# A change to a kernel

A Trainium2 kernel in raw Bass for eight cores. Each change is traced through the code before it is run; then its result is given, and at the end why.

## The inputs

From the reference program:

~~~python
kernel_name = 'mk_metaformer_d1_conv_nchw384_0df0a3'
~~~

The reference program's inputs, by name, type and shape, before any split over the cores:

~~~text
x: float32 [8, 384, 32, 32]
L0_conv_qkv_w: float32 [384, 1152]
L0_conv_qkv_b: float32 [1152]
L0_conv_proj_w: float32 [384, 384]
L0_conv_proj_b: float32 [384]
L0_conv_mlp_w1: float32 [2, 192]
L0_conv_mlp_b1: float32 [192]
L0_conv_mlp_w2: float32 [192, 8]
L0_conv_mlp_b2: float32 [8]
L0_ffn_W1: float32 [1536, 384]
L0_ffn_b1: float32 [1536]
L0_ffn_W2: float32 [384, 1536]
L0_ffn_b2: float32 [384]
~~~

## The kernel

This version passes the check below. Parts that the changes do not touch are left out, as marked.

~~~python
from contextlib import ExitStack
import concourse.bass as bass
from concourse import mybir
F32 = mybir.dt.float32
F16 = mybir.dt.float16
ALU = mybir.AluOpType
ACT = mybir.ActivationFunctionType
AX_X = mybir.AxisListType.X
P = 128
B, C, HT, WD = 8, 384, 32, 32
CORES = B
N = HT * WD
KC = C // P
HEADS = 8
D = C // HEADS
PAIRS = HEADS // 2
SEAT = P // 2
NT = N // P
RT = P // WD
HALF = N // 2
HT2 = NT // 2
MLP = max(32, C // 2)
MH = MLP // 2
FF = 4 * C
FK = FF // P
QB, QEPS = 128.0, 1e-5
CLIP = QB - QEPS
GROUPS = 5
FB = (B // GROUPS) * GROUPS
G1, G2 = FF // GROUPS, C // GROUPS
# ... lines 31 to 39 stand in the diff
QBUF = PAIRS
KEEP = 6
Z = 5
UNITS = 2 * PAIRS
QH, QL, KH, KL = range(4)
FOLD = C // 2
# ... lines 46 to 48 left out
LOTS = [[(0, r + n, c) for n in range(LOT)] for r in range(0, FK, LOT) for c in range(KC)]
LOTS += [[(1, r, c + n) for n in range(LOT // KC) for r in range(KC)] for c in range(0, FK, LOT // KC)]
SIGNS = (FK, FF // HALF * KC)
LOTS1 = sum(lot[0][0] == 0 for lot in LOTS)
LAST = UNITS - 1
# ... lines 54 to 93 left out
    sign1.4 e6.6 sign1.5 sign1.6 sign1.7 sign1.8 split e6.7 s7.1 sums6 e7.2 e7.0 lot6 parts5 e7.1 s7.4 e7.3 parts6
    e7.5 e7.4 lot7 lot8 square1.0.0 e7.6 square1.0.1 square1.0.2 e7.7 lot9 sums7 lot10 lot11 var1.0 parts7 high1.0.0
    high1.0.1 high1.0.2 fa0.0 fa1.0 square1.1.0 square1.1.1 fa2.0 square1.1.2 fa3.0 fa4.0 var1.1 fa5.0 fa6.0 fa7.0
    high1.1.0 high1.1.1 high1.1.2 fa8.0 fa9.0 fa10.0 fa11.0 fa0.1 fa1.1 fa2.1 fa3.1 fa4.1 fa5.1 fa6.1 fa7.1 fa8.1
    fa9.1 fa10.1 fa11.1""")
# ... lines 99 to 105 stand in the diff
PV_AT = {tuple(at): n for n, at in enumerate(at for kind, *at in PE_ORDER if kind == "pv")}
OUTS = [(m, f) for f in range(2) for m in range(KC)]
SHARED_OUTS = (2,)
OWN_OUTS = (0, 1, 3, 4, 5)
FINISH = (("above", 0), ("above", 1), ("both", 2), ("above", 3), ("above", 4), ("above", 5), ("below", 0), ("below", 1),
          ("below", 3), ("below", 4), ("below", 5))
PIECES = [(m, f, slice(f * HALF, (f + 1) * HALF)) for m, f in OUTS[:-1]]
PIECES += [(KC - 1, 1, slice(HALF + n * HALF // 2, HALF + (n + 1) * HALF // 2)) for n in range(2)]
# ... lines 114 to 120 stand in the diff
        if step[0] not in WITH_TILE:
            continue
        small = step in (("ot", LAST), ("rb", LAST)) or step[0] in ("mean", "var", "rstd") and step[1:] == (1, 1)
        slot = RING + count[1] % 2 if small else count[0] % RING
        places[("qk", *step[1:]) if step[0] == "qkh" else step] = (slot, uses[slot])
        uses[slot] += 1
        count[small] += 1
    return places
PLACE = ring_places()
def metaformer(nc, x, qkv_w, qkv_b, proj_w, proj_b, mlp_w1, mlp_b1, mlp_w2, mlp_b2, W1, b1, W2, b2, live_in, out):
    x_v = x.rearrange("(k p) h w -> p k (h w)", p=P)
    out_v = out.rearrange("(k p) h w -> p k (h w)", p=P)
    tab = nc.dram_tensor("tab", (HEADS, PTS), F32, kind="Internal").ap()
    es = ExitStack()
    def sbuf(name, shape, dt=F32):
        return es.enter_context(nc.sbuf_tensor(name, shape, dt))
    def sem(name):
        return es.enter_context(nc.semaphore(name))
    with es:
        program(nc, sbuf, sem, es, x_v, out_v, tab, qkv_w, qkv_b, proj_w, proj_b, mlp_w1, mlp_b1, mlp_w2, mlp_b2,
                W1, b1, W2, b2, live_in)
def program(nc, sbuf, sem, es, x_v, out_v, tab, qkv_w, qkv_b, proj_w, proj_b, mlp_w1, mlp_b1, mlp_w2, mlp_b2,
            W1, b1, W2, b2, live_in):
    ident, mean_w = (sbuf(n, [P, P]) for n in ("ident", "mean_w"))
    idh = sbuf("idh", [P, P], F16)
    pick = sbuf("pick", [P, 2])
    eps = sbuf("eps", [P, 2])
    t = sbuf("t", [P, KC, N])
    xn = sbuf("xn", [P, 2, KC, N], F16)
    bias = sbuf("bias", [P, 2, 2, ROW])
    room = sbuf("room", [P, 7680])
    qk = sbuf("qk", [P, QBUF, 4, N], F16)
    v = sbuf("v", [P, NT, HEADS, SEAT])
    zp = sbuf("zp", [P, Z, 2, HALF])
    xo = sbuf("xo", [P, PAIRS, N])
    quot = sbuf("quot", [P, HALF])
    bv = quot[:, 0:C]
    std, rstd = (sbuf(n, [P, NT]) for n in ("std", "rstd"))
# ... lines 159 to 168 stand in the diff
    mask = [sbuf(f"mask{i}", [P, rows[i], GROUPS]) for i in range(2)]
    prod = [sbuf(f"prod{i}", [P, rows[i], GROUPS]) for i in range(2)]
    part = sbuf("part", [P, FK, FOLD_TO])
    rs, rm, live = ([sbuf(f"{n}{i}", [P, rows[i]]) for i in range(2)] for n in ("rs", "rm", "live"))
    gs, gm = ([sbuf(f"{n}{i}", [P, GROUPS]) for i in range(2)] for n in ("gs", "gm"))
    def f16(flat, cols):
        return flat.bitcast(F16).rearrange("p (k n) -> p k n", n=cols)
    QKC = 2 * HEADS * SEAT
    WC = QKC + C
    wh = f16(room[:, 0:KC * WC // 2], WC)
    wl = f16(room[:, KC * WC // 2:KC * WC], WC)
    wtmp = room[:, KC * WC:KC * (WC + 3 * C)].rearrange("p (k n) -> p k n", n=3 * C)
    raw_cols, cols = FK * C, (C, FF)
    raw = [room[:, 0:raw_cols].rearrange("p (k n) -> p k n", n=n) for n in cols]
    sg = [xn[:, :, :, :].rearrange("p s k n -> p (s k n)")[:, 0:raw_cols].rearrange("p (k n) -> p k n", n=n)
          for n in cols]
    w1t = f16(room[:, raw_cols:raw_cols + KC * FF // 2], FF)
    wph, wpl = (f16(room[:, n * PAIRS * C // 2:(n + 1) * PAIRS * C // 2], C) for n in range(2))
    w2t = f16(room[:, PAIRS * C:PAIRS * C + FK * C // 2], C)
    made = bias[:, 1, :, :].rearrange("p h n -> p (h n)")
# ... lines 189 to 191 left out
    CH = 2 * HALF
    HID = 6
    hid = [(made[0:MH, c * CH:(c + 1) * CH] if c < HID else v_flat[0:MH, (c - HID) * CH:(c - HID + 1) * CH])
           .rearrange("p (a n) -> p a n", a=2) for c in range(TCH)]
    pre = [qk_flat[0:MH, c * CH:(c + 1) * CH].rearrange("p (a y x) -> p a y x", a=2, x=PITCH) for c in range(TCH)]
    tab_s = zp_flat[:, 4 * N:4 * N + 2 * HALF].rearrange("p (r n) -> p r n", r=2)
    small = made[:, HID * CH:]
    steps_y, at_y, at_x = (small[0:MH, 2 * PITCH * n:2 * PITCH * (n + 1)] for n in range(3))
    at_y, at_x = (a.rearrange("p (a n) -> p a n", a=2) for a in (at_y, at_x))
    small = small[:, 6 * PITCH:]
    w1c = small[0:MH, 0:4].rearrange("p (k a) -> p k a", a=2)
# ... lines 203 to 208 stand in the diff
    xc = [xo[:, 0:KC, :], qk_flat[:, 0:KC * N].rearrange("p (k n) -> p k n", n=N)]
    sq = [zp_flat[:, 0:KC * N].rearrange("p (k n) -> p k n", n=N),
          qk_flat[:, KC * N:2 * KC * N].rearrange("p (k n) -> p k n", n=N)]
    xs = [[zp_flat[:, KC * N + f * HALF:KC * N + (f + 1) * HALF] for f in range(2)],
          [room[:, PAIRS * C + FK * C // 2:raw_cols][:, 0:HALF]] * 2]
    fold = xn[:, :, :, :].rearrange("p s k n -> p (s k n)").bitcast(F32)[:, raw_cols // 2:raw_cols // 2 + BLOCK * FOLD]\
        .rearrange("p (k n) -> p k n", n=FOLD)
    y = bias[:, :, :, :].rearrange("p s h n -> p (s h n)")[:, 0:FK * N].rearrange("p (f k n) -> p k f n", f=2, n=HALF)
    y2 = xo
    NV = NT * HEADS * SEAT // HALF
    h = [(v_flat[:, n * HALF:(n + 1) * HALF] if n < NV else qk_flat[:, (n - NV) * HALF:(n - NV + 1) * HALF])
         .bitcast(F16).rearrange("p (s n) -> p s n", s=2) for n in range(2 * FK)]
    ring = [es.enter_context(nc.psum_tensor(f"ring{i}", [P, 2 * HALF], F32)) for i in range(RING)]
    acc = es.enter_context(nc.psum_tensor("acc", [P, 2, HALF], F32))
# ... lines 223 to 230 stand in the diff
             "t_ready", "xo_high", "xo_low", "qkb_pads", "bv_in",
             "max0", "max1", "am0", "am1", "link0", "link1",
             "s_ready0", "s_ready1", "bound", "g_ready", "hh_ready", "hl_ready", "clipped", "out_ready", "scaled",
             "shared_clipped", "shared_out", "y_part", "fb_done", "y2_ready",
             "out_done")
    S = {n: sem("s_" + n) for n in names}
    x_in = [sem(f"x_in{k}") for k in range(KC)]
    pre_ready = [sem(f"pre_ready{i}") for i in range(2)]
    raw_in = [sem(f"raw_in{i}") for i in range(2)]
    bias_in = [sem(f"bias_in{p}") for p in range(PAIRS)]
    max_in = [sem(f"max_in{i}") for i in range(2)]
    def taken(eng, tile):
        slot, c = PLACE[tile]
        eng.wait_ge(free[slot], c + 1)
        if slot >= RING and c == 0:
            eng.wait_ge(S["osb_ready"], UNITS - 1 + slot - RING)
        return tiles[slot], ready[slot]
    def filled(eng, tile):
        slot, c = PLACE[tile]
        eng.wait_ge(ready[slot], c + 1)
        return tiles[slot], free[slot]
    def read(eng, tile):
        slot, c = PLACE[tile]
        eng.wait_ge(free[slot], c + 2)
    def backwards(a):
        return bass.AP(a.tensor, a.offset + a.shape[1] - 1, [list(a.ap[0]), [-1, a.shape[1]]])
    def half(f):
        return slice(f * HALF, (f + 1) * HALF)
    def unit(u):
        return u // 2, u % 2
    def seat(hh):
        return slice(hh * SEAT, (hh + 1) * SEAT)
    def rows_of(a, at, heads, lines):
        dims = [list(d) for d in a.ap]
        return bass.AP(a.tensor, a.offset + at, [*dims[:heads], [PITCH, lines], [1, WD]])
    def image(a, heads=1):
        return a.rearrange("p (h y x) -> p h y x", h=heads, x=WD) if heads > 1 else \
            a.rearrange("p (y x) -> p y x", x=WD)
    def score_bias(u, j):
        p, f = unit(u)
        return rows_of(bias[:, p % 2, :, :], (RT * j + (HT // 2) * (1 - f)) * PITCH, 2, HT // 2)
    def max_bias(u, hh, i):
        p, f = unit(u)
        return rows_of(bias[:, p % 2, hh, :], (HT - RT - RT * (HT2 * f + i)) * PITCH, 1, HT)
    PARTS = [(k, a) for a in (0, QKC) for k in range(KC)]
    def weight_views(k, a):
        if a == 0:
            return (wtmp[:, k, 0:2 * C].rearrange("p (b d) -> p b d", d=D),
                    *(w[:, k, 0:QKC].rearrange("p (b d) -> p b d", d=SEAT)[:, :, 0:D] for w in (wh, wl)))
        return wtmp[:, k, 2 * C:], wh[:, k, a:], wl[:, k, a:]
    def remainder(eng, ops, ln, f, k, done):
        n = (2 * ln + f) * KC + k
        eng.wait_ge(S["xh_ready"], n + 1)
        ops.tensor_tensor(xn[:, 1, k, half(f)], xc[ln][:, k, half(f)], xn[:, 0, k, half(f)], ALU.subtract)\
            .then_inc(S[done], 1)
    FOLDS = FK // BLOCK * 5
    whole = [MH, 2, TDY, PITCH]
    def pre_chunk(eng, ops, c):
        eng.wait_ge(S["coord"], 7)
        ops.tensor_tensor(pre[c], at_y[:, :, c * TDY:(c + 1) * TDY].unsqueeze(3).to_broadcast(whole),
                          at_x.unsqueeze(2).to_broadcast(whole), ALU.add).then_inc(pre_ready[c % 2], 1)
    def probs(u, j):
        return zp[:, (u * NT + j) % Z, :, :]
    def lines(a):
        return a.rearrange("p h (y x) -> p h y x", x=WD)
    def probs_free(eng, u, j):
        n = u * NT + j
        if n >= Z:
            eng.wait_ge(S["pv_done"], PV_AT[divmod(n - Z, NT)] + 1)
# ... lines 300 to 307 stand in the diff
            if i < 2:
                if i == 1:
                    sp.wait_ge(S["signs"], FK)
                else:
# ... lines 312 to 318 stand in the diff
                sp.dma_start(wp[SEAT * hh:SEAT * hh + D, :, :],
                             proj_w.rearrange("(p t d) n -> t d p n", t=2, d=D)[hh]).then_inc(S["wp_in"], 16)
        with nc.allow_non_contiguous_dma(reason="biases by partition"):
            for k in range(2):
                sp.dma_start(w1c[:, k, :], mlp_w1[k].rearrange("(a p) -> p a", a=2)).then_inc(S["mlp_in"], 16)
            sp.dma_start(b1c, mlp_b1.rearrange("(a p) -> p a", a=2)).then_inc(S["mlp_in"], 16)
            for k in range(KC):
                sp.dma_start(t[:, k, :], x_v[:, k, :]).then_inc(x_in[k], 16)
            sp.wait_ge(S["pads"], 2)
            sp.dma_start(w2p[:, :, 0:HEADS], mlp_w2.rearrange("(a p) n -> p a n", a=2)).then_inc(S["mlp2_in"], 16)
            for c in range(RT):
                sp.dma_start(b2c[c * 32:c * 32 + HEADS, :], mlp_b2.rearrange("(p a) -> p a", a=1))\
# ... lines 331 to 340 stand in the diff
            for c in range(RT):
                sp.dma_start(tab.rearrange("h (r c n) -> c h r n", r=2, c=RT)[c], tab_s[c * 32:c * 32 + HEADS, :, :])\
# ... lines 343 to 354 stand in the diff
                if (u, j) not in POOLED:
                    read(sp, ("s", u, j))
            sp.wait_ge(S["pool_added"], sum(at <= (u, NT - 1) for at in POOLED))
            load_bias(sp, p, range(RT))
# ... lines 359 to 363 left out
        for i, n in enumerate(OWN_OUTS):
            m, f = OUTS[n]
            sp.wait_ge(S["out_ready"], i + 1)
            sp.dma_start(out_v[:, m, half(f)], t[:, m, half(f)]).then_inc(S["out_done"], 16)
        sp.wait_ge(S["out_done"], 16 * 2 * KC)
    @block.gpsimd
    def _(pool):
        nc.gpsimd.iota(steps_y[:, 0:PITCH], [[-1, PITCH]], base=HT - 1, channel_multiplier=0,
                       allow_small_or_imprecise_dtypes=True).then_inc(S["iotas"], 1)
        nc.gpsimd.memset(w2p, 0.0).then_inc(S["pads"], 1)
        nc.gpsimd.memset(b2c, 0.0).then_inc(S["pads"], 1)
# ... lines 375 to 381 stand in the diff
            if n:
                pool.wait_ge(S["masks"], n)
            nc.gpsimd.affine_select(out=tile, in_=tile, compare_op=op, fill=fill, base=base, pattern=pattern,
                                    channel_multiplier=step).then_inc(S["masks"], 1)
            n += 1
        def clear(tile, value=0.0):
            nonlocal n
            nc.gpsimd.memset(tile, value).then_inc(S["masks"], 1)
            n += 1
        clear(ident[:, :])
        shape(ident[:, :], 0, [[-1, P]], 1)
        clear(pick[:, :])
        shape(pick[:, :], -D, [[-SEAT, 2]], 1)
        clear(qkb_cs[:, :])
        for hh in range(2):
            shape(qkb_cs[:, PAIRS:], -D - SEAT * hh, [[0, PAIRS]], 1, CS)
        for c in range(1, TCH, 2):
            pre_chunk(pool, nc.gpsimd, c)
        for s, (k, a) in enumerate(PARTS):
# ... lines 401 to 403 left out
            pool.wait_ge(S["lifted"], 1 + s // KC)
            src, high, rest = weight_views(k, a)
            nc.gpsimd.tensor_tensor(rest, src, high, ALU.subtract).then_inc(S["wl_ready"], 1)
        pool.wait_ge(S["tab_made"], TCH)
        nc.gpsimd.memset(v[:, :, :, D:], 1.0).then_inc(S["ones"], 1)
        for i, g in enumerate((G1, G2)):
            clear(mask[i][:, :, :], 1.0)
            for base, mult in ((0, 1), (g - 1, -1)):
                shape(mask[i][:, :, :], base, [[mult * P, rows[i]], [-mult * g, GROUPS]], mult, 0.0, ALU.is_ge)
# ... lines 413 to 419 stand in the diff
                if n == FOLD_TO and i and not block:
                    pool.wait_ge(S["gsums"], 1)
                if folds:
                    pool.wait_ge(S["folded"], folds)
                to = fold[:, :, 0:n] if n > FOLD_TO else part[:, at, :]
                nc.gpsimd.tensor_tensor(to, src[:, :, 0:n], src[:, :, n:2 * n], ALU.add).then_inc(S["folded"], 1)
                src, n, folds = fold, n // 2, folds + 1
        def clear_pads():
            for j in range(NT):
                if (3, j) not in POOLED:
                    read(pool, ("s", 3, j))
# ... lines 431 to 434 left out
        def quotients_rest(u):
            p, f = unit(u)
            pool.wait_ge(S["xo_high"], u + 1)
            nc.gpsimd.tensor_tensor(xo_parts[:, p, f, 1, :], quot[:, :], xo_parts[:, p, f, 0, :], ALU.subtract)\
# ... lines 439 to 445 stand in the diff
            remainder(pool, nc.gpsimd, ln, f, k, "xl_pool")
        does = {"pads": clear_pads, "split": split_rest, "parts": quotients_rest, "s": add_bias, "fold": fold_rows,
                "rest": rest}
        for kind, *at in POOL_ORDER:
            does[kind](*at)
        for i, n in enumerate(SHARED_OUTS):
            m, f = OUTS[n]
            pool.wait_ge(S["shared_clipped"], len(SHARED_OUTS))
            nc.gpsimd.tensor_tensor(t[:, m, half(f)], t[:, m, half(f)], y2[:, m, half(f)], ALU.add)\
                .then_inc(S["shared_out"], 1)
    @block.tensor
    def _(pe):
        def table_chunk(c):
            pe.wait_ge(S["hid_ready"], c + 1)
            g = 32 * (c % RT)
            for a in range(2):
# ... lines 462 to 467 stand in the diff
            nc.tensor.matmul(buf[:, 0:HALF], mean_w[:, :], xs[ln][f], start=True, stop=True).then_inc(done, 1)
        def variances(ln, f):
            buf, done = taken(pe, ("var", ln, f))
            pe.wait_ge(S["sqs_ready"], (2 * ln + f + 1) * (KC - 1))
# ... lines 472 to 475 left out
        def spread_rstd(ln, f):
            buf, done = taken(pe, ("rstd", ln, f))
            pe.wait_ge(S["rstd_ready"], 2 * ln + f + 1)
            for i in range(HT2):
                c = f * HT2 + i
                last = nc.tensor.matmul(buf[:, i * P:(i + 1) * P], rstd[:, c:c + 1].to_broadcast([P, P]), ident[:, :],
# ... lines 482 to 487 left out
        def project_qk(s, p, f):
            buf, done = taken(pe, ("qk", s, p)) if f == 0 else (tiles[PLACE["qk", s, p][0]], ready[PLACE["qk", s, p][0]])
            at = (s * PAIRS + p) * P
            for n, (w, x_s, k) in enumerate(terms):
                if (s, p) == (0, 0) and n < KC:
                    pe.wait_ge(S["xh_ready"], f * KC + k + 1)
                elif (s, p, f) == (0, 0, 0) and n < 2 * KC:
                    pe.wait_ge(S["wl_ready"], k + 1)
# ... lines 496 to 505 left out
        def project_v(n2):
            buf, done = taken(pe, ("v", n2))
            if n2 == 0:
                pe.wait_ge(S["wl_ready"], 2 * KC)
                pe.wait_ge(S["xh_ready"], 2 * KC)
                normalised(0, 1)
            for e in range(2):
                at = (2 * n2 + e) * P
                for n, (w, s, k) in enumerate(terms):
                    last = nc.tensor.matmul(buf[:, e * HALF:e * HALF + C], xn[:, s, k, at:at + P], w[:, k, QKC:WC],
                                            start=n == 0, stop=n == len(terms) - 1)
            last.then_inc(done, 1)
        def max_scores(u, n):
            p, f = unit(u)
            i, hh = divmod(n, 2)
            if n == 0:
                pe.wait_ge(S["qh_ready"], 2 * (p + 1))
            buf, done = taken(pe, ("m", u, n))
# ... lines 524 to 528 left out
        def turn_maxima(u):
            buf, done = taken(pe, ("ct", u))
            read(pe, ("m", u, NT - 1))
            nc.tensor.transpose(buf[0:2 * HT2, 0:P], cm[:, u % 2, :], ident[:, :]).then_inc(done, 1)
# ... lines 533 to 544 left out
        def values(u, j):
# ... lines 546 to 548 left out
            if first:
                if u == 0:
                    pe.wait_ge(S["ones"], 1)
                    pe.wait_ge(S["tab_ready"], 2)
# ... lines 553 to 567 left out
        def spread_sums(u):
            buf, done = taken(pe, ("rb", u))
            read(pe, ("ot", u)) if u == LAST else pe.wait_ge(S["rc_ready"], u + 1)
# ... lines 571 to 580 left out
        def turn_lot(q):
            buf, done = taken(pe, ("lot", q))
            i = LOTS[q][0][0]
            if q in (0, LOTS1):
                pe.wait_ge(S["idh_ready"], 1)
                pe.wait_ge(S["signs"], sum(SIGNS[:i + 1]))
# ... lines 587 to 590 left out
        def project_out(step, m, f, pairs):
            buf, done = taken(pe, (step, m, f))
# ... lines 593 to 600 left out
        def project_most(m, f):
            project_out("pa", m, f, range(PAIRS - 1))
        def project_last(m, f):
            project_out("pb", m, f, range(PAIRS - 1, PAIRS))
        def first_layer(o, f):
            buf, done = taken(pe, ("fa", o, f))
            if o == f == 0:
                read(pe, ("lot", LOTS1 - 1))
# ... lines 609 to 617 left out
        def spread_max(s):
            buf, done = taken(pe, ("gam", s))
            pe.wait_ge(S[f"am{s}"], 1)
            nc.tensor.matmul(buf[:, 0:P], am1[:, s:s + 1].to_broadcast([P, P]), ident[:, :], start=True, stop=True)\
                .then_inc(done, 1)
        def second_layer(pieces):
            bufs = []
            for n in pieces:
                m, f, at = PIECES[n]
                if f == 0:
                    buf, done = taken(pe, ("fb", m))
                else:
                    buf, done = tiles[PLACE["fb", m][0]], S["fb_done"]
                if n == len(PIECES) - 1:
                    read(pe, ("fb", m))
                bufs.append((m, f, at, buf[:, bank_of(n)], done))
            for k in range(FK):
                for s in range(2):
                    pe.wait_ge(S[("hh_ready", "hl_ready")[s]], bufs[0][1] * FK + k + 1)
                    for m, f, at, buf, done in bufs:
                        src = h[f * FK + k][:, s, at.start - f * HALF:at.stop - f * HALF]
                        last = nc.tensor.matmul(buf, w2t[:, k, m * P:(m + 1) * P], src,
                                                start=k == 0 and s == 0, stop=k == FK - 1 and s == 1)
                        if k == FK - 1 and s == 1:
                            last.then_inc(done, 1)
        def keep_clock(n):
            for _ in range(n):
                nc.tensor.matmul(acc[:, 0, 0:P], mean_w[:, :], mean_w[:, :], start=True, stop=True)
        pe.wait_ge(S["consts"], 3)
# ... lines 647 to 652 stand in the diff
            variances(0, f)
        pe.wait_ge(S["masks"], 4)
        for f in range(2):
            spread_rstd(0, f)
        does = {"qkh": project_first, "qk": project_second, "v": project_v, "m": max_scores, "ct": turn_maxima, "s": scores, "pv": values,
                "ot": turn_sums, "rb": spread_sums, "gsum": group_sums, "lot": turn_lot, "pa": project_most,
                "pb": project_last, "fa": first_layer, "mean": means, "var": variances, "rstd": spread_rstd}
# ... lines 660 to 670 left out
    def _(act):
        def square(ln, f, k):
            if k < KC - 1:
                act.wait_ge(S["xc_ready"], (2 * ln + f) * (KC - 1) + k + 1)
            else:
                read(act, ("mean", ln, f))
            nc.scalar.activation(sq[ln][:, k, half(f)], xc[ln][:, k, half(f)], ACT.Square).then_inc(S["sq_ready"], 1)
        def deviation(ln, f):
            buf, done = filled(act, ("var", ln, f))
            nc.scalar.activation(std[:, f * HT2:(f + 1) * HT2], buf[:, 0:HT2], ACT.Sqrt, bias=eps[:, ln:ln + 1])\
                .then_inc(done, 1)
        def high_part(ln, f, k):
            if ln == 1 and k == 0:
                filled(act, ("lot", len(LOTS) - 1))
            if k < KC - 1:
                act.wait_ge(S["xn_ready"], (2 * ln + f) * (KC - 1) + k + 1)
            else:
                read(act, ("rstd", ln, f))
            nc.scalar.activation(xn[:, 0, k, half(f)], xc[ln][:, k, half(f)], ACT.Copy).then_inc(S["xh_ready"], 1)
        def qk_high(s, p):
# ... lines 691 to 697 stand in the diff
            buf, done = filled(act, ("ct", u))
            if u >= 2:
                act.wait_ge(max_in[u % 2], 32 * (u // 2))
            nc.scalar.activation(ct[:, u % 2, :], buf[0:2 * HT2, 0:P], ACT.Copy, scale=-1.0 / CS).then_inc(done, 1)
            p, f = unit(u)
            read(act, ("ct", u))
            for hh in range(2):
                act.dma_start(qk[SEAT * hh + D:SEAT * hh + D + 1, p, QH, half(1 - f)],
                              ct[hh * HT2:(hh + 1) * HT2, u % 2, :]).then_inc(max_in[u % 2], 16)
        def scores_out(u, j):
            buf, done = filled(act, ("s", u, j))
            probs_free(act, u, j)
            nc.scalar.activation(probs(u, j), buf[:, :].rearrange("p (h n) -> p h n", h=2), ACT.Copy).then_inc(done, 1)
        def exponentials(u, j):
            if (u, j) in POOLED:
                act.wait_ge(S["pool_added"], POOLED.index((u, j)) + 1)
            else:
                read(act, ("s", u, j))
            nc.scalar.activation(probs(u, j), probs(u, j), ACT.Exp, scale=SCALE).then_inc(S["p_ready"], 1)
        def products_out(u):
# ... lines 718 to 720 left out
            if u < LAST:
# ... lines 722 to 724 left out
                for hh in range(2):
                    row = xo[SEAT * hh + D:SEAT * hh + D + 1, p, half(f)]
                    act.dma_start(sums[:, hh, :], row.rearrange("o (t i) -> o t i", i=HT2)).then_inc(S["sums_in"], 16)
        def quotients_high(u):
            p, f = unit(u)
# ... lines 730 to 736 stand in the diff
        def split_weights():
            act.wait_ge(S["wp_lifted"], 1)
            act.wait_ge(S["signs"], sum(SIGNS))
            nc.scalar.activation(wph, wp, ACT.Copy).then_inc(S["wp_high"], 1)
        def take_signs(i, n):
            act.wait_ge(S["chain"], 5 * (i + 1))
            if i == 1 and n == 0:
                filled(act, ("lot", LOTS1 - 1))
            r, part = divmod(n, SIGNS[i] // rows[i])
            at = slice(None) if i == 0 else half(part)
            nc.scalar.activation(sg[i][:, r, at], raw[i][:, r, at], ACT.Sign, bias=rm[i][:, r:r + 1],
                                 scale=live[i][:, r:r + 1]).then_inc(S["signs"], 1)
        def lot_out(q):
            buf, done = filled(act, ("lot", q))
# ... lines 751 to 754 left out
        def first_out(o, f):
            buf, done = filled(act, ("fa", o, f))
            if o == 0:
                for j in range(NT):
# ... lines 759 to 766 stand in the diff
                nc.scalar.activation(y[:, o, f, at], buf[:, at], ACT.Identity, bias=b1s[:, o:o + 1])\
                    .then_inc(done if n == parts - 1 else S["y_part"], 1)
        def second_out(n):
            m, f, at = PIECES[n]
            if f == 0:
                buf, done = filled(act, ("fb", m))
            else:
                buf, done = tiles[PLACE["fb", m][0]], S["y2_ready"]
                act.wait_ge(S["fb_done"], n - KC + 1)
            nc.scalar.activation(y2[:, m, at], buf[:, bank_of(n)], ACT.Identity, bias=b2s[:, m:m + 1]).then_inc(done, 1)
        for s in free:
            act.sem_inc(s, 1)
        def high_weights(parts):
            for k, a in parts:
                src, high, _ = weight_views(k, a)
                nc.scalar.activation(high, src, ACT.Copy, scale=WS).then_inc(S["wh_ready"], 1)
        for c in range(TCH):
            act.wait_ge(pre_ready[c % 2], c // 2 + 1)
            nc.scalar.activation(hid[c], pre[c].rearrange("p a y x -> p a (y x)"), ACT.Gelu).then_inc(S["hid_ready"], 1)
# ... lines 786 to 788 left out
        act.wait_ge(S["tab_out"], 16 * RT)
        load_bias(act, 0, range(RT // 2, RT))
        act.wait_ge(S["wqkv_in"], 16)
# ... lines 792 to 798 left out
        act.wait_ge(S["masks"], 2)
        nc.scalar.activation(idh[:, :], ident[:, :], ACT.Copy).then_inc(S["idh_ready"], 1)
        does = {"qk": qk_high, "ct": maxima_out, "s": scores_out, "e": exponentials, "sums": products_out,
                "sign": take_signs, "lot": lot_out, "fa": first_out, "square": square, "var": deviation,
# ... lines 803 to 806 left out
        for f in range(2):
            for k in range(FK):
# ... lines 809 to 821 left out
    def _(dve):
        def channel_sum(ln, f):
            for k in range(KC):
                dve.wait_ge(x_in[k], 16) if ln == 0 else read(dve, ("pb", k, f))
                if k > 0:
# ... lines 827 to 829 left out
                    nc.vector.tensor_tensor(xs[ln][f], t[:, 0, half(f)] if k == 1 else xs[ln][f], t[:, k, half(f)],
                                            ALU.add).then_inc(S["xs_ready"], 1)
        def centred(ln, f, k):
            buf, done = filled(dve, ("mean", ln, f))
            nc.vector.tensor_tensor(xc[ln][:, k, half(f)], t[:, k, half(f)], buf[:, 0:HALF], ALU.subtract)\
                .then_inc(S["xc_ready"] if k < KC - 1 else done, 1)
        def square_sum(ln, f):
            for k in range(1, KC):
# ... lines 838 to 841 left out
                nc.vector.tensor_tensor(sq[ln][:, 0, half(f)], sq[ln][:, 0, half(f)], sq[ln][:, k, half(f)], ALU.add)\
                    .then_inc(S["sqs_ready"], 1)
        def inverse(ln, f):
            read(dve, ("var", ln, f))
            at = slice(f * HT2, (f + 1) * HT2)
            nc.vector.reciprocal(rstd[:, at], std[:, at]).then_inc(S["rstd_ready"], 1)
        def normalise(ln, f, k):
            buf, done = filled(dve, ("rstd", ln, f))
            nc.vector.tensor_tensor(xc[ln][:, k, half(f)], xc[ln][:, k, half(f)], buf[:, 0:HALF], ALU.mult)\
# ... lines 851 to 853 left out
        def qk_rest(s, p):
            buf, done = filled(dve, ("qk", s, p))
            c = s * PAIRS + p
            dve.wait_ge(S["qh_ready"], 2 * p + s + 1)
            nc.vector.scalar_tensor_tensor(out=qk[:, p, KL if s else QL, :],
                                           in0=buf[:, :] if s else backwards(buf[:, :]), scalar=qkb[:, c:c + 1],
                                           in1=qk[:, p, KH if s else QH, :], op0=ALU.add, op1=ALU.subtract)\
                .then_inc(done, 1)
        def v_out(n2):
            buf, done = filled(dve, ("v", n2))
            if n2 == 0:
                dve.wait_ge(S["bv_in"], 16)
            for e in range(2):
                last = nc.vector.scalar_tensor_tensor(out=v[:, 2 * n2 + e, :, 0:D],
                                                      in0=buf[:, e * HALF:e * HALF + C].rearrange("p (h d) -> p h d", d=D),
                                                      scalar=1.0 / WS, in1=bv.rearrange("p (h d) -> p h d", d=D),
                                                      op0=ALU.mult, op1=ALU.add)
            last.then_inc(done, 1)
        def row_max(u, n):
# ... lines 873 to 879 stand in the diff
                                           scalar=-3.0e38, op0=ALU.add, op1=ALU.max,
                                           accum_out=cm[:, u % 2, to:to + 1]).then_inc(done, 1)
        def add_bias(u, j):
            buf, done = filled(dve, ("s", u, j))
            probs_free(dve, u, j)
            nc.vector.tensor_tensor(lines(probs(u, j)), image(buf[:, :], 2), score_bias(u, j), ALU.add)\
                .then_inc(done, 1)
        def divide(u):
            p, f = unit(u)
            buf, done = filled(dve, ("rb", u))
            if u:
                dve.wait_ge(S["xo_low"], u)
            nc.vector.tensor_tensor(quot[:, :], xo[:, p, half(f)], buf[:, 0:HALF], ALU.mult).then_inc(done, 1)
        def inverse_sums(u):
# ... lines 894 to 897 left out
            buf, done = filled(dve, ("ot", u))
# ... lines 899 to 905 left out
        def row_sums(i):
            shape = [P, rows[i], GROUPS]
            dve.wait_ge(S["folded"], FOLDS * (i + 1))
            dve.wait_ge(S["masks"], 7 + 3 * (i + 1))
            link(nc.vector.tensor_reduce(out=rs[i][:, :], in_=part[:, :, :].rearrange("p (k b) n -> p k (b n)", k=rows[i]),
                                         axis=AX_X, op=ALU.add))
            link(nc.vector.tensor_tensor(prod[i][:, :, :], mask[i][:, :, :],
                                         rs[i][:, :].unsqueeze(2).to_broadcast(shape), ALU.mult))
            nc.vector.tensor_reduce(out=gs[i][:, :], in_=prod[i][:, :, :].rearrange("p k g -> p g k"), axis=AX_X,
                                    op=ALU.add).then_inc(S["gsums"], 1)
            link(nc.vector.tensor_reduce(out=live[i][:, :], in_=mask[i][:, :, :], axis=AX_X, op=ALU.add))
        def group_means(i):
            g, shape = (G1, G2)[i], [P, rows[i], GROUPS]
            buf, done = filled(dve, ("gsum", i))
            nc.vector.tensor_scalar(gm[i][:, :], buf[:, 0:GROUPS], -float(C) / (g * cols[i]), None, ALU.mult)\
                .then_inc(done, 1)
            read(dve, ("gsum", i))
            link(nc.vector.tensor_tensor(prod[i][:, :, :], mask[i][:, :, :],
                                         gm[i][:, :].unsqueeze(1).to_broadcast(shape), ALU.mult))
            link(nc.vector.tensor_reduce(out=rm[i][:, :], in_=prod[i][:, :, :], axis=AX_X, op=ALU.add))
        def residual(step, m, f):
            buf, done = filled(dve, (step, m, f))
            if step == "pa" and m == 0:
                dve.wait_ge(S["t_ready"], KC)
            if step == "pb":
                read(dve, ("pa", m, f))
            nc.vector.scalar_tensor_tensor(out=t[:, m, half(f)], in0=buf[:, 0:HALF], scalar=1.0 / WS,
                                           in1=t[:, m, half(f)], op0=ALU.mult, op1=ALU.add).then_inc(done, 1)
# ... lines 934 to 940 left out
        def scale_of(s, n):
# ... lines 942 to 944 left out
            buf, done = filled(dve, ("gam", s))
            nc.vector.tensor_reduce(out=gam[:, s:s + 1], in_=buf[:, 0:P], axis=AX_X, op=ALU.max).then_inc(done, 1)
            read(dve, ("gam", s))
            nc.vector.tensor_scalar(ge[:, s:s + 1], gam[:, s:s + 1], QEPS, 1.0 / QB, ALU.add, ALU.mult)\
# ... lines 949 to 951 left out
        def first_max(o, f):
            if (o, f) == (FK - 1, 1):
                dve.wait_ge(S["y_part"], 1)
                largest(y[:, o, f, 0:HALF // 2], 0, f * FK + o)
                read(dve, ("fa", o, f))
                largest(y[:, o, f, HALF // 2:], 0, f * FK + o + 1)
                return
            read(dve, ("fa", o, f))
            largest(y[:, o, f, :], 0, f * FK + o)
        def hidden(k, f):
            n = f * FK + k
            dve.wait_ge(S["g_ready"], n + 1)
            nc.vector.tensor_scalar(h[n][:, 0, :], y[:, k, f, :], CLIP, None, ALU.min).then_inc(S["hh_ready"], 1)
            dve.wait_ge(S["hh_ready"], n + 1)
            nc.vector.scalar_tensor_tensor(out=h[n][:, 1, :], in0=y[:, k, f, :], scalar=CLIP,
                                           in1=h[n][:, 0, :], op0=ALU.min, op1=ALU.subtract)\
                .then_inc(S["hl_ready"], 1)
        for w in (wh, wl):
            nc.vector.memset(w[:, :, 0:QKC].rearrange("p k (b d) -> p k b d", d=SEAT)[:, :, :, D:], 0.0)\
                .then_inc(S["coord"], 1)
        dve.wait_ge(S["iotas"], 1)
        nc.vector.tensor_scalar(steps_y[:, PITCH:], steps_y[:, 0:PITCH], 1.0 / (HT - 1), None, ALU.mult)\
            .then_inc(S["coord"], 1)
        dve.wait_ge(S["coord"], 3)
        dve.wait_ge(S["mlp_in"], 48)
        for a in range(2):
            nc.vector.tensor_scalar(at_y[:, a, :], steps_y[:, PITCH:], w1c[:, 0, a:a + 1], b1c[:, a:a + 1],
                                    ALU.mult, ALU.add).then_inc(S["coord"], 1)
            nc.vector.tensor_scalar(at_x[:, a, :], steps_y[:, PITCH:], w1c[:, 1, a:a + 1], None, ALU.mult)\
                .then_inc(S["coord"], 1)
        def lift(columns, parts):
            dve.wait_ge(S["wh_ready"], parts)
            nc.vector.tensor_scalar(wtmp[:, :, columns], wtmp[:, :, columns], WS, None, ALU.mult).then_inc(S["lifted"], 1)
        def table_out(r):
            dve.wait_ge(S["tab_made"], RT * (r + 1))
            nc.vector.tensor_scalar(tab_s[:, r, :], acc[:, r, :], b2c, 1.0 / SCALE, ALU.add, ALU.mult)\
                .then_inc(S["tab_ready"], 1)
# ... lines 989 to 992 left out
        dve.wait_ge(S["mlp2_in"], 16 * (RT + 1))
        for r in range(2):
            table_out(r)
        for f in range(2):
            for k in range(KC):
                centred(0, f, k)
# ... lines 999 to 1011 stand in the diff
            for k in range(1, KC):
                rest(0, f, k)
        lift(slice(2 * C, 3 * C), 2 * KC)
        def lift_weights():
            dve.wait_ge(S["wp_in"], 32)
            nc.vector.tensor_scalar(wp, wp, WS, None, ALU.mult).then_inc(S["wp_lifted"], 1)
        does = {"split": lift_weights, "qk": qk_rest, "v": v_out, "m": row_max, "s": add_bias, "ot": inverse_sums,
                "rb": divide, "gsum": group_means, "pa": residual_most, "pb": residual_last, "centre": centred,
                "norm": normalise, "rest": rest, "xs": channel_sum, "sq": square_sum, "rsum": row_sums,
                "rstd": inverse, "fa": first_max}
# ... lines 1022 to 1030 stand in the diff
        for n, (m, f, at) in enumerate(PIECES):
            if f == 0:
                read(dve, ("fb", m))
            else:
                dve.wait_ge(S["y2_ready"], n - KC + 1)
# ... lines 1036 to 1038 left out
        dve.wait_ge(S["bound"], 2)
        for step, n in FINISH:
            m, f = OUTS[n]
            tile = y2[:, m, half(f)]
            if step == "above":
                nc.vector.tensor_scalar(tile, tile, sc[:, 1:2], hi[:, 0:1], ALU.mult, ALU.min).then_inc(S["clipped"], 1)
            elif step == "below":
                dve.wait_ge(S["clipped"], OWN_OUTS.index(n) + 1)
                nc.vector.scalar_tensor_tensor(out=t[:, m, half(f)], in0=tile, scalar=lo[:, 0:1], in1=t[:, m, half(f)],
                                               op0=ALU.max, op1=ALU.add).then_inc(S["out_ready"], 1)
            else:
                dve.wait_ge(S["scaled"], SHARED_OUTS.index(n) + 1)
                nc.vector.tensor_scalar(tile, tile, hi[:, 0:1], lo[:, 0:1], ALU.min, ALU.max)\
                    .then_inc(S["shared_clipped"], 1)
_SHAPES = {"x": (C, HT, WD), "L0_conv_qkv_w": (C, 3 * C), "L0_conv_qkv_b": (3 * C,), "L0_conv_proj_w": (C, C),
           "L0_conv_proj_b": (C,), "L0_conv_mlp_w1": (2, MLP), "L0_conv_mlp_b1": (MLP,),
           "L0_conv_mlp_w2": (MLP, HEADS), "L0_conv_mlp_b2": (HEADS,), "L0_ffn_W1": (FF, C), "L0_ffn_b1": (FF,),
           "L0_ffn_W2": (C, FF), "L0_ffn_b2": (C,), "live": (1, 1)}
def build(nc):
    args = [nc.dram_tensor(name, shape, F32, kind="ExternalInput").ap() for name, shape in _SHAPES.items()]
    metaformer(nc, *args, nc.dram_tensor("out", (C, HT, WD), F32, kind="ExternalOutput").ap())
# ... lines 1060 to 1071 left out
~~~

## The check

Each version is built for the chip and then run in the instruction-level simulator with its race detector on. The run must end, and the outputs must be finite and agree with the reference within bounds. A version can fail by a data race, a semaphore race, a deadlock, NaN or inf, wrong values, a read of memory that it has not written, or a refusal by the build. The simulator fills memory that was never written with NaN and refuses most reads of bytes that still belong to an earlier tile.

## Change 1, to the kernel above

~~~diff
--- before.py
+++ after.py
@@ -31,9 +31,12 @@
 WS = 16.0
 SCALE = D ** -0.5 / (WS * WS)
 CS = 2048.0
+VECTORS = (FK, KC, KC, 16)
+ROWS = sum(VECTORS[:3]) + 8
 PITCH = 2 * HT
 PTS = 2 * HT * PITCH
 ROW = (HT + NT * RT - RT - 1) * PITCH + WD
+SEGS = (1, 4, 4, 4)
 TCH = PTS // HALF
 TDY = HALF // PITCH
 RING = 3
@@ -99,7 +102,7 @@
 POOL_ORDER = order("""
     s0.1 s0.4 s1.1 s1.4 s2.1 s2.4 s3.1 parts0 s3.4 fold0.0 fold0.1 fold0.2 s4.1 s4.4 parts1 s5.1 parts2 pads s5.4
     fold1.0 fold1.1 fold1.2 s6.1 parts3 s6.4 parts4 split s7.1 parts5 parts6 s7.4 parts7 rest1.0.0 rest1.1.0""")
-FIRST = [("mean", 0, 0), ("mean", 0, 1), ("var", 0, 0), ("var", 0, 1), ("rstd", 0, 0), ("rstd", 0, 1)]
+FIRST = [("turn",), ("mean", 0, 0), ("mean", 0, 1), ("var", 0, 0), ("var", 0, 1), ("rstd", 0, 0), ("rstd", 0, 1)]
 LATE = [("gam", 0)] + [("fb", m) for m in range(KC)] + [("gam", 1)]
 POOLED = [tuple(at) for kind, *at in POOL_ORDER if kind == "s"]
 E_AT = {tuple(at): n for n, at in enumerate(at for kind, *at in ACT_ORDER if kind == "e")}
@@ -114,7 +117,7 @@
 def bank_of(n):
     at = PIECES[n][2]
     return at if n < len(PIECES) - 1 else slice(at.start - HALF, at.stop - HALF)
-WITH_TILE = ("qkh", "v", "m", "ct", "s", "rb", "gsum", "lot", "pa", "pb", "mean", "var", "rstd", "ot", "fa", "fb", "gam")
+WITH_TILE = ("turn", "qkh", "v", "m", "ct", "s", "rb", "gsum", "lot", "pa", "pb", "mean", "var", "rstd", "ot", "fa", "fb", "gam")
 def ring_places():
     places, uses, count = {}, [0] * (RING + 2), [0, 0]
     for step in FIRST + PE_ORDER + LATE:
@@ -159,10 +162,11 @@
     cm = sbuf("cm", [P, 2, 2 * HT2])
     ct = sbuf("ct", [2 * HT2, 2, P], F16)
     rc, sums = (sbuf(n, [P, 2, HT2]) for n in ("rc", "sums"))
-    qkb, qkb_in, qkb_cs = (sbuf(n, [P, 2 * PAIRS]) for n in ("qkb", "qkb_in", "qkb_cs"))
-    pb = sbuf("pb", [P, KC])
-    b1s, b2s = sbuf("b1s", [P, FK]), sbuf("b2s", [P, KC])
-    flag, hi, lo = (sbuf(n, [P, 1]) for n in ("flag", "hi", "lo"))
+    qkb, qkb_cs = (sbuf(n, [P, 2 * PAIRS]) for n in ("qkb", "qkb_cs"))
+    cols_in = sbuf("cols_in", [P, ROWS + 1])
+    b1s, pb, b2s = (cols_in[:, at:at + n] for at, n in ((0, FK), (FK, KC), (FK + KC, KC)))
+    flag = cols_in[:, ROWS:ROWS + 1]
+    hi, lo = (sbuf(n, [P, 1]) for n in ("hi", "lo"))
     am = sbuf("am", [P, 2, 2 * FK + 1])
     am1, gam, ge, sc = (sbuf(n, [P, 2]) for n in ("am1", "gam", "ge", "sc"))
     rows = (FK, KC)
@@ -203,6 +207,9 @@
     b1c = small[0:MH, 4:6]
     b2c = small[:, 6:7]
     w2p = small[0:MH, 8:8 + 2 * 32].rearrange("p (a n) -> p a n", a=2)
+    small = small[:, 8 + 2 * 32:]
+    vectors = small[0:ROWS, 0:P]
+    live_row = small[0:1, P:P + 1]
     wp = qk_flat[:, 2 * N:2 * N + PAIRS * C].rearrange("p (k n) -> p k n", n=C)
     xo_parts = xo[:, :, :].rearrange("p a n -> p (a n)").bitcast(F16)\
         .rearrange("p (a f s n) -> p a f s n", a=PAIRS, f=2, s=2)
@@ -223,8 +230,8 @@
     tiles = [*ring, *(acc[:, f, :] for f in range(2))]
     ready = [sem(f"ready{i}") for i in range(len(tiles))]
     free = [sem(f"free{i}") for i in range(len(tiles))]
-    names = ("iotas", "pads", "consts", "masks", "mlp_in", "mlp2_in", "wqkv_in", "qkb_in_s", "late_in", "flag_in",
-             "coord", "hid_ready", "tab_ready", "tab_made", "tab_out", "lifted", "wh_ready", "wl_ready", "qkb_ready",
+    names = ("iotas", "pads", "consts", "masks", "mlp_in", "mlp2_in", "wqkv_in", "vec_in",
+             "coord", "hid_ready", "tab_ready", "tab_made", "tab_out", "lifted", "wh_ready", "wl_ready", "cols_ready",
              "pool_added", "xc_ready", "sq_ready", "xs_ready", "sqs_ready", "rstd_ready", "folded", "xn_ready",
              "xh_ready", "xl_pool", "xl_dve", "qh_ready", "ones", "p_ready", "pv_done", "osb_ready", "sums_in",
              "rc_ready", "chain", "gsums", "signs", "idh_ready", "wp_pads", "wp_in", "wp_lifted", "wp_high", "wp_low",
@@ -300,8 +307,10 @@
     block = es.enter_context(nc.Block())
     def load_bias(eng, p, parts):
         for r in parts:
-            src = bass.AP(tab.tensor, tab.offset + 2 * p * PTS + r * PITCH, [[1, WD], [PTS, 2], [1, ROW]])
-            eng.dma_start(bias[r * WD:(r + 1) * WD, p % 2, :, :], src).then_inc(bias_in[p], 16)
+            for c in range(SEGS[p]):
+                n = ROW // SEGS[p]
+                src = bass.AP(tab.tensor, tab.offset + 2 * p * PTS + r * PITCH + c * n, [[1, WD], [PTS, 2], [1, n]])
+                eng.dma_start(bias[r * WD:(r + 1) * WD, p % 2, :, c * n:(c + 1) * n], src).then_inc(bias_in[p], 16)
     @block.sync
     def _(sp):
         def load_weights(i):
@@ -312,7 +321,10 @@
                     for step in (("qk", 1, 3), ("v", NT // 2 - 1)):
                         read(sp, step)
                 sp.wait_ge(max_in[1], 32 * (2 + i))
-                sp.dma_start(raw[i], (W1, W2)[i].rearrange("(k p) n -> p k n", p=P)).then_inc(raw_in[i], 16)
+                src = (W1, W2)[i].rearrange("(k p) n -> p k n", p=P)
+                for c in range(cols[i] // C):
+                    at = slice(c * C, (c + 1) * C)
+                    sp.dma_start(raw[i][:, :, at], src[:, :, at]).then_inc(raw_in[i], 16)
                 return
             sp.wait_ge(S["wp_pads"], 1)
             for hh in range(2):
@@ -331,10 +343,13 @@
                     .then_inc(S["mlp2_in"], 16)
             sp.dma_start(wtmp, qkv_w.rearrange("(k p) n -> p k n", p=P)).then_inc(S["wqkv_in"], 16)
             sp.wait_ge(S["qkb_pads"], 1)
-            for hh in range(2):
-                at = qkv_b[hh * D:hh * D + 1]
-                sp.dma_start(qkb_in[SEAT * hh:SEAT * hh + D, :],
-                             bass.AP(at.tensor, at.offset, [[1, D], [2 * D, 2 * PAIRS]])).then_inc(S["qkb_in_s"], 16)
+            at = 0
+            for n, vector in zip(VECTORS, (b1, proj_b, b2)):
+                sp.dma_start(vectors[at:at + n, :], vector.rearrange("(k p) -> k p", p=P)).then_inc(S["vec_in"], 16)
+                at += n
+            sp.dma_start(vectors[at:at + 2 * PAIRS, :].rearrange("c (h d) -> c h d", d=SEAT)[:, :, 0:D],
+                         qkv_b[0:2 * C].rearrange("(c h d) -> c h d", h=2, d=D)).then_inc(S["vec_in"], 16)
+            sp.dma_start(live_row, live_in).then_inc(S["vec_in"], 16)
             sp.dma_start(bv, qkv_b[2 * C:3 * C].rearrange("(a n) -> a n", a=1).to_broadcast([P, C]))\
                 .then_inc(S["bv_in"], 16)
             sp.wait_ge(S["tab_ready"], 2)
@@ -343,12 +358,8 @@
                     .then_inc(S["tab_out"], 16)
             sp.wait_ge(S["tab_out"], 16 * RT)
             load_bias(sp, 0, range(RT // 2))
+            read(sp, ("turn",))
             load_bias(sp, 1, range(RT))
-        with nc.allow_non_contiguous_dma(reason="biases by partition"):
-            sp.dma_start(pb[:, :], proj_b.rearrange("(k p) -> p k", p=P)).then_inc(S["late_in"], 16)
-            sp.dma_start(b1s[:, :], b1.rearrange("(k p) -> p k", p=P)).then_inc(S["late_in"], 16)
-            sp.dma_start(b2s[:, :], b2.rearrange("(k p) -> p k", p=P)).then_inc(S["late_in"], 16)
-            sp.dma_start(flag[:, :], live_in.to_broadcast([P, 1])).then_inc(S["flag_in"], 16)
         def next_bias(p):
             u = 2 * p - 3
             for j in range(NT):
@@ -375,7 +386,7 @@
         nc.gpsimd.memset(mean_w[:, :], 1.0 / C).then_inc(S["consts"], 1)
         nc.gpsimd.memset(eps[:, 0:1], 1e-6).then_inc(S["consts"], 1)
         nc.gpsimd.memset(eps[:, 1:2], 1e-5).then_inc(S["consts"], 1)
-        nc.gpsimd.memset(qkb_in[:, :], 0.0).then_inc(S["qkb_pads"], 1)
+        nc.gpsimd.memset(vectors, 0.0).then_inc(S["qkb_pads"], 1)
         n = 0
         def shape(tile, base, pattern, step, fill=1.0, op=ALU.not_equal):
             nonlocal n
@@ -413,7 +424,7 @@
         folds = 0
         def fold_rows(i, block):
             nonlocal folds
-            pool.wait_ge(raw_in[i], 16)
+            pool.wait_ge(raw_in[i], 16 * cols[i] // C)
             at = slice(block * BLOCK, (block + 1) * BLOCK)
             src, n = raw[i].rearrange("p k (b n) -> p (k b) n", n=C)[:, at, :], FOLD
             while n >= FOLD_TO:
@@ -439,7 +450,7 @@
                 .then_inc(S["xo_low"], 1)
         def add_bias(u, j):
             read(pool, ("s", u, j))
-            pool.wait_ge(bias_in[u // 2], 16 * RT)
+            pool.wait_ge(bias_in[u // 2], 16 * RT * SEGS[u // 2])
             scores = lines(probs(u, j))
             nc.gpsimd.tensor_tensor(scores, scores, score_bias(u, j), ALU.add).then_inc(S["pool_added"], 1)
         def rest(ln, f, k):
@@ -462,6 +473,13 @@
                 last = nc.tensor.matmul(acc[g:g + 32, c // RT, :], w2p[:, a, :], hid[c][:, a, :], start=a == 0,
                                         stop=a == 1)
             last.then_inc(S["tab_made"], 1)
+        def turn_vectors():
+            buf, done = taken(pe, ("turn",))
+            pe.wait_ge(S["vec_in"], 80)
+            pe.wait_ge(S["masks"], 2)
+            nc.tensor.transpose(buf[:, 0:ROWS], vectors, ident[0:ROWS, 0:ROWS])
+            nc.tensor.matmul(buf[:, ROWS:ROWS + 1], live_row.to_broadcast([1, P]), ident[0:1, 0:1], start=True, stop=True)\
+                .then_inc(done, 1)
         def means(ln, f):
             buf, done = taken(pe, ("mean", ln, f))
             pe.wait_ge(S["xs_ready"], (2 * ln + f + 1) * (KC - 1))
@@ -647,6 +665,7 @@
         pe.wait_ge(S["mlp2_in"], 16 * (RT + 1))
         for c in range(TCH):
             table_chunk(c)
+        turn_vectors()
         for f in range(2):
             means(0, f)
         for f in range(2):
@@ -691,7 +710,7 @@
             buf, _ = filled(act, ("qk", s, p))
             c = s * PAIRS + p
             if (s, p) == (0, 0):
-                act.wait_ge(S["qkb_ready"], 2)
+                read(act, ("turn",))
             nc.scalar.activation(qk[:, p, KH if s else QH, :], buf[:, :] if s else backwards(buf[:, :]),
                                  ACT.Identity, bias=qkb[:, c:c + 1]).then_inc(S["qh_ready"], 1)
         def maxima_out(u):
@@ -730,7 +749,6 @@
             read(act, ("rb", u))
             nc.scalar.activation(xo_parts[:, p, f, 0, :], quot[:, :], ACT.Copy).then_inc(S["xo_high"], 1)
         def lift_image():
-            act.wait_ge(S["late_in"], 48)
             for m in range(KC):
                 nc.scalar.activation(t[:, m, :], t[:, m, :], ACT.Identity, bias=pb[:, m:m + 1])\
                     .then_inc(S["t_ready"], 1)
@@ -759,8 +777,6 @@
                     if (5 + 2 * f, j) not in POOLED:
                         read(act, ("s", 5 + 2 * f, j))
                 act.wait_ge(S["pool_added"], sum(at <= (5 + 2 * f, NT - 1) for at in POOLED))
-            if o == f == 0:
-                act.wait_ge(S["late_in"], 48)
             parts = 2 if (o, f) == (FK - 1, 1) else 1
             for n in range(parts):
                 at = slice(n * HALF // parts, (n + 1) * HALF // parts)
@@ -873,7 +889,7 @@
             p, f = unit(u)
             i, hh = divmod(n, 2)
             if f == 0 and n == 0:
-                dve.wait_ge(bias_in[p], 16 * RT)
+                dve.wait_ge(bias_in[p], 16 * RT * SEGS[p])
             buf, done = filled(dve, ("m", u, n))
             to = hh * HT2 + HT2 - 1 - i
             nc.vector.tensor_tensor_reduce(out=image(buf[:, :]), in0=image(buf[:, :]), in1=max_bias(u, hh, i), scale=1.0,
@@ -999,13 +1015,13 @@
         for f in range(2):
             square_sum(0, f)
         lift(slice(0, 2 * C), KC)
-        dve.wait_ge(S["qkb_in_s"], 32)
+        buf, done = filled(dve, ("turn",))
+        nc.vector.tensor_copy(cols_in[:, :], buf[:, 0:ROWS + 1]).then_inc(S["cols_ready"], 1)
         dve.wait_ge(S["masks"], 7)
-        nc.vector.tensor_scalar(qkb_in[:, :], qkb_in[:, :], WS, None, ALU.mult).then_inc(S["qkb_ready"], 1)
+        nc.vector.scalar_tensor_tensor(out=qkb[:, :], in0=buf[:, ROWS - 2 * PAIRS:ROWS], scalar=WS, in1=qkb_cs[:, :],
+                                       op0=ALU.mult, op1=ALU.add).then_inc(done, 1)
         for f in range(2):
             inverse(0, f)
-        dve.wait_ge(S["qkb_ready"], 1)
-        nc.vector.tensor_tensor(qkb[:, :], qkb_in[:, :], qkb_cs[:, :], ALU.add).then_inc(S["qkb_ready"], 1)
         for f in range(2):
             for k in range(KC):
                 normalise(0, f, k)
@@ -1022,9 +1038,9 @@
         for kind, *at in DVE_ORDER:
             does[kind](*at)
         scale_of(0, 2 * FK + 1)
-        dve.wait_ge(S["flag_in"], 16)
-        nc.vector.tensor_scalar(hi[:, :], flag[:, :], CLIP, None, ALU.mult).then_inc(S["bound"], 1)
-        nc.vector.tensor_scalar(lo[:, :], flag[:, :], -CLIP, None, ALU.mult).then_inc(S["bound"], 1)
+        dve.wait_ge(S["cols_ready"], 1)
+        nc.vector.tensor_scalar(hi[:, :], flag, CLIP, None, ALU.mult).then_inc(S["bound"], 1)
+        nc.vector.tensor_scalar(lo[:, :], flag, -CLIP, None, ALU.mult).then_inc(S["bound"], 1)
         for f in range(2):
             for k in range(FK):
                 hidden(k, f)
~~~

### Trace

1. Inventory, in diff order.
 - Constants `VECTORS`, `ROWS`, `SEGS`.
 - `FIRST` and `WITH_TILE` gain a `turn` tile, which shifts the ring.
 - `cols_in` [P, ROWS+1] replaces `pb`, `b1s`, `b2s`, `flag`; `qkb_in` goes.
 - `vectors` and `live_row` are new views in `small` (inside `bias[:, 1]`).
 - Semaphores: `vec_in` and `cols_ready` in; `qkb_in_s`, `late_in`, `flag_in`, `qkb_ready` out.
 - `load_bias` is segmented, with waits on `bias_in`; the weight load is split, with a wait on `raw_in`.
 - SP: loads into `vectors`, `read(sp, ("turn",))`, and a removed block of small DMAs.
 - Pool: the memset moves to `vectors`.
 - PE: `turn_vectors`.
 - ACT: the `qk_high` wait becomes a read of `turn`; two `late_in` waits go.
 - DVE: a copy and a fused op read the `turn` tile; `hi`/`lo` wait on `cols_ready`.

2. Shapes. FK=12 and KC=3, so `ROWS = 12+3+3+8 = 26` and `cols_in` has 27 columns. The fourth `VECTORS` entry, 16, is used by neither the slice nor `zip`. The DMA rows start at 0, 12 and 15, and the qkv rows are 18..25. The column views are b1s 0:12, pb 12:15, b2s 15:18, flag 26; the fused op reads `ROWS - 2*PAIRS:ROWS` = 18:26. All match. The removed SBUF columns are 8+12+3+3+1 = 27, so growth is nil.

3. Does the new `small` region fit, and who else writes there? PITCH=64 and ROW=59*64+32=3808, so `made` has 7616 columns. `hid` chunks 0..5 take 6144, leaving 1472; 384 go to the steps, leaving 1088; 72 more cover w1c, b1c, b2c and w2p. `vectors` takes the next 128 and `live_row` one, leaving room. No printed view overlaps them until `load_bias(1)`.

4. First writes. Pool: `memset(vectors, 0.0).then_inc(S["qkb_pads"], 1)`; SP waits `qkb_pads >= 1` before its loads. Rows 0..17 are filled completely, rows 18..25 at columns 0:48 and 64:112, with the zeros remaining between. `live_row` is one element, fully loaded. Five DMAs of 16 give 80, which PE's `wait_ge(S["vec_in"], 80)` requires in full. The Trainium skill's DMA page says only the full count means landed, and 80 is the full total.

5. qkv order: `"(c h d) -> c h d"`, h=2, d=48 over 768 gives offset 96c+48h+d. The old pattern was hh*48 + d + 96c. Same values; row c becomes column c with partition 64h+d.

6. PE operands. The transpose takes `vectors` [26,128] with `ident[0:26, 0:26]` into `buf[:, 0:26]`: K=26, M=128, N=26. The matmul takes a [1,128] broadcast of `live_row` and `ident[0:1,0:1]` into [128,1]: live on every partition. `masks >= 2` follows the identity's clear and its ordered shape. The second instruction's start=True clears written bits of the bank; does that spoil the transposed columns? The Trainium skill's PSUM page states that bits are cleared, not data, and nothing accumulates here. Only the matmul signals; matmuls complete in program order per the TensorE page, so `ready` covers both.

7. Ring. `turn` has slot 0, c=0; mean00 and mean01 slots 1, 2; var00 slot 0 with c=1; var01 slot 1; rstd00 slot 2; rstd01 slot 0. All later ring tiles shift by one modulo 3, so neighbour relations hold, and waits go through `PLACE`. The `fb` tiles are three consecutive entries, still distinct slots. PE takes `turn` at `free[0] >= 1` from ACT's initial `sem_inc`; DVE's fused op makes it 2; var00 waits for 2.

8. Could this new edge close a cycle? var00 now waits for DVE's fused op, which comes after centring, `square_sum` and `lift(slice(0, 2 * C), KC)`. The lift waits `wh_ready >= 3` from ACT. If ACT ran `deviation(0, 0)` before its first high weights, var00 would wait on lift, lift on ACT and ACT on var00. ACT's lines 792 to 798 are left out, so that order is not printed. What is printed is `act.wait_ge(S["wqkv_in"], 16)` directly ahead of them, a wait the weights need and the deviations do not; it is consistent with weights first. No printed line makes a cycle, but this stays a residual doubt.

9. Other waits on that path. DVE's `masks >= 7`: Pool gives 2 for ident, 2 for pick, 3 for qkb_cs, all before its `pre_chunk` loop. `vec_in` is issued by SP before its `tab_ready` wait. PE's turn precedes the means but needs only SP and Pool. SP's `read(sp, ("turn",))` comes after `tab_out` and half of bias 0, so nothing ACT needs for bias 0 is behind it. No cycle appears.

10. DVE pair. `tensor_copy` fills 27 columns from PSUM into SBUF. The fused op has one PSUM and one SBUF input and writes buf*16 + qkb_cs into `qkb`, the same arithmetic as the old two ops. It signals `free[0]`. Does that cover the earlier copy too? The Trainium skill says VectorE is strict FIFO; the second op also depends on nothing the copy writes. `v_out` relies on the same last-signal form.

11. Readers of the columns. `qk_high(0,0)` reads `turn` (`free[0] >= 2`). `lift_image` and `first_out` lost `late_in`; do they follow something? ACT's layer-0 `high_part` waits on DVE's normalise results, issued after the copy, and `first_out` and `second_out` come after the attention. The exact slot of `lift_image` lies in left-out lines, but its results are first needed by `residual("pa", 0, ...)`, late, so a place after `qk_high` is the natural one. `hi` and `lo` wait `cols_ready >= 1`, whose only increment is the copy. `qk_rest` waits `qh_ready`, behind ACT's read.

12. Does `load_bias(1)` overwrite `vectors` too early? SP waits `free[0] >= 2`, after DVE consumed the PSUM result, hence after PE's reads. Closed by that line; ident and w2p reads are older.

13. Segments. 3808/4 = 952 exactly; c=0 covers 0:952, c=3 covers 2856:3808, with source offset c*952 matching. p=0: 4 DMAs, total 64 (`16*RT*1`). p=1..3: 16 DMAs, 256 = `16*RT*4`, as both Pool and DVE wait.

14. Weights. i=0: one piece, wait 16*384//384 = 16. i=1: `cols[1]//C` = 4 pieces of 384 columns in [P,3,384], wait 64. Signs follow `chain`, which follows the folds. Full totals throughout.

15. Weighing. The riskiest new access is the bias-1 load over `vectors`, closed by `read(sp, ("turn",))`. The only open point is ACT's left-out order against the var00 slot. The printed counts, shapes and orderings agree, so the forecast is a pass, with a hang as the small alternative.

Verdict before the run: it passes the check (chance of passing: 85 in 100).

### Result

The version passed the check. It also gave the right result on a Trainium2 chip.

## Why change 1 passed

A near version failed with a data race:

~~~text
RaceCondition: Single-core race (core 0)
WRITE(bias) without proper synchronization with prior op READ(bias) which is PE instruction #17, but this WRITE is only synchronized with PE instructions through #16. The current op is SDMA packets on HWDGE queue of SP (qSPDynamicHW) engines 0,1,2,3,4,5,6,7,8,9,10,11,12,13,14,15 (#26 on engine 0).
Prior Instruction I-406 :  PE Matmult wait:S[s_masks]>=2 out=[dt.float32@ring0_set:[[1024, 128], [1, 26]]] in=[dt.float32@ident_set:[[128, 26], [1, 26]], dt.float32@bias_set+14216:[[15232, 26], [1, 128]]] start_tensor_calc=True stop_tensor_calc=True is_transpose=True tile_size=(32, 128) tile_position=(0, 0) 
[cut]
~~~

From that version to this one:

~~~diff
--- before.py
+++ after.py
@@ -359,4 +359,5 @@
             sp.wait_ge(S["tab_out"], 16 * RT)
             load_bias(sp, 0, range(RT // 2))
+            read(sp, ("turn",))
             load_bias(sp, 1, range(RT))
         def next_bias(p):
~~~

The place most likely to break is the memory under `vectors`. It is cut from `small`, the tail of `made`, which is `bias[:, 1, :, :]`. `load_bias(sp, 1, range(RT))` writes that same half, since `p % 2` is 1, and covers all 3808 columns of both heads in four segments of 952. PE reads `vectors` in `nc.tensor.transpose(buf[:, 0:ROWS], vectors, ident[0:ROWS, 0:ROWS])`.

The line that orders the two is `read(sp, ("turn",))`. It makes SP wait for `free[0] >= 2`, an increment made by DVE's `scalar_tensor_tensor` after `filled(dve, ("turn",))`, so after PE's completed transpose and the flag matmul behind it.

The near version differs by that one line. Its message names the pair: a write of `bias` from SP's DMA queue against PE instruction #17, a transposing matmul into `ring0` that reads `bias_set+14216` with 26 partitions and 128 columns. The write was synchronized with PE only through #16. The earlier `tab_out` wait reaches back through `tab_ready` to the table matmuls, which precede the transpose on PE, and no further.

The rule comes from the code and the message: a DMA that overwrites a buffer last read by another engine's compute instruction needs a wait that follows its last reader. The pass on the chip is reported, not explained, by the run.

The trace in hindsight. Step 12 decided it, naming the overwritten bytes and the closing line; step 4 secured the first writes.

Step 11 is not shown false, but its answer for `lift_image` is unsupported by the printed code: it rested on left-out lines and "the natural one". Step 15 therefore undercounts when it calls ACT's order against the var00 slot "the only open point". Step 8 likewise rested on left-out ACT lines.

The recounts hold: `made` has 7616 columns, 1472 remain after `hid`, 1088 after the steps, `vec_in` reaches 80, `bias_in` 64 and 256, `raw_in` 16 and 64.

The pass settles the hang doubt of step 8 and the `pb` order of step 11 for this program. Two clauses are false, and neither changes the verdict. Step 12 says "`ident` and w2p reads are older", but `ident` is a tensor of its own outside `bias`, which the load does not touch and which `spread_rstd` still reads later; only `w2p` lies in the overwritten half. Step 9 says that PE's turn "needs only SP and Pool", but it also needs ACT, for the first `free[0]` increment and, through the table chunks ahead of it, for `hid_ready`.

To carry over. When small inputs are staged in a region that a later DMA reuses, find the staging buffer's last reader and check that the queue issuing the overwrite waits for something that follows that reader, not merely for an earlier instruction on the same engine.
